# Joint Q/K projection in one matmul pair, with Q copied to the upper partitions by DMA, and the semaphores and load order reworked around it

A Trainium2 kernel in raw Bass, reviewed for correctness before it was run.

## The reference

~~~python
import numpy as np
import jax
import jax.numpy as jnp
def _softmax(x, axis=-1):
    return jax.nn.softmax(x, axis=axis)
def _gelu(x):
    return jax.nn.gelu(x, approximate=True)
def _silu(x):
    return jax.nn.silu(x)
def _sigmoid(x):
    return jax.nn.sigmoid(x)
def _layernorm(x, axis=-1, eps=1e-05):
    m = jnp.mean(x, axis=axis, keepdims=True)
    v = jnp.var(x, axis=axis, keepdims=True)
    return (x - m) / jnp.sqrt(v + eps)
def _scatter_add(tgt, idx, src, axis=0):
    return tgt.at[idx].add(src)
def _segment_sum(src, seg, n):
    return jax.ops.segment_sum(src, seg, n)
kernel_name = 'mk_adj_resnorm_d1_adj_r2_9a4d7a'
def setup_inputs(seed: int=0):
    np.random.seed(seed)
    _w = jnp.asarray
    def _rec_inputs():
        import jax
        import jax.numpy as jnp
        _gk = jax.random.key(seed)
        x = -0.0005207 + 1.001 * jax.random.normal(jax.random.fold_in(_gk, 1), (8, 1024, 64), jnp.float32)
        _a = jax.random.bernoulli(jax.random.fold_in(_gk, 2), 0.0078125, (1024, 1024))
        _a = jnp.logical_or(_a, jnp.swapaxes(_a, -1, -2))
        _a = jnp.logical_or(_a, jnp.eye(1024, dtype=bool))
        _af = _a.astype(jnp.float32)
        _af = _af * jax.random.uniform(jax.random.fold_in(_gk, 3), (1024, 1024), jnp.float32, 0.05, 1)
        adj = _af
        return (x, adj)
    x, adj = _rec_inputs()
    def _L0_gnn_setup():
        import jax, jax.numpy as jnp
        import numpy as np
        B, N, C_IN, C_OUT = (16, 1024, 64, 64)
        key = jax.random.key(seed)
        ks = jax.random.split(key, 7)
        scale = 1.0 / np.sqrt(C_IN)
        return {'x': jax.random.normal(ks[0], (B, N, C_IN), dtype=jnp.float32), 'adj': jax.random.uniform(ks[1], (N, N), dtype=jnp.float32), 'Wq': jax.random.normal(ks[2], (C_OUT, C_IN), dtype=jnp.float32) * scale, 'bq': jax.random.normal(ks[3], (C_OUT,), dtype=jnp.float32) * scale, 'Wk': jax.random.normal(ks[4], (C_OUT, C_IN), dtype=jnp.float32) * scale, 'bk': jax.random.normal(ks[5], (C_OUT,), dtype=jnp.float32) * scale, 'Wv': jax.random.normal(ks[6], (C_OUT, C_IN), dtype=jnp.float32) * scale}
    _L0_gnn_all = _L0_gnn_setup()
    _L0_gnn_in = {k: v for k, v in _L0_gnn_all.items() if k in ('Wq', 'bq', 'Wk', 'bk', 'Wv')}
    del _L0_gnn_all
    return {'x': x, 'adj': adj, 'L0_gnn_Wq': _L0_gnn_in['Wq'], 'L0_gnn_bq': _L0_gnn_in['bq'], 'L0_gnn_Wk': _L0_gnn_in['Wk'], 'L0_gnn_bk': _L0_gnn_in['bk'], 'L0_gnn_Wv': _L0_gnn_in['Wv']}
def reference(x, adj, L0_gnn_Wq, L0_gnn_bq, L0_gnn_Wk, L0_gnn_bk, L0_gnn_Wv):
    import jax
    import jax.numpy as jnp
    def _L0_gnn_ref(x, adj, Wq, bq, Wk, bk, Wv):
        import jax, jax.numpy as jnp
        import numpy as np
        B, N, C_IN, C_OUT = (16, 1024, 64, 64)
        Q = jnp.einsum('bnc,oc->bno', x, Wq) + bq
        K = jnp.einsum('bnc,oc->bno', x, Wk) + bk
        V = jnp.einsum('bnc,oc->bno', x, Wv)
        score = jnp.einsum('bnc,bmc->bnm', Q, K)
        score = jax.nn.softmax(score, axis=1)
        score = jnp.einsum('bnm,mc->bnc', score, adj)
        out = jnp.einsum('bnm,bmc->bnc', score, V)
        return out
    x = _layernorm(x + _L0_gnn_ref(x, adj, L0_gnn_Wq, L0_gnn_bq, L0_gnn_Wk, L0_gnn_bk, L0_gnn_Wv), axis=-1)
    return x
_drawn_inputs = setup_inputs
def setup_inputs(seed=0):
    import zlib
    import numpy as np
    out = dict(_drawn_inputs(seed))
    spreads = {}
    factors = {}
    for name, (base, spread) in spreads.items():
        noise = np.random.default_rng([zlib.crc32(name.encode()), seed]).standard_normal(out[name].shape)
        drawn = base * np.exp(spread * noise) if base else spread * noise
        out[name] = jnp.asarray(drawn.astype(out[name].dtype))
    for name, factor in factors.items():
        out[name] = (out[name] * factor).astype(out[name].dtype)
    return out
~~~

## The kernel before

This version passed the check below.

~~~python
from contextlib import ExitStack
import concourse.bass as bass
from concourse import mybir
F32 = mybir.dt.float32
F32R = mybir.dt.float32r
ALU = mybir.AluOpType
ACT = mybir.ActivationFunctionType
AX_X = mybir.AxisListType.X
B, N, C = 8, 1024, 64
P = 128
NCH = N // P
BANK = 512
HALVES = N // BANK
STEPS = NCH // 2
EPS = 1e-5
SCORE_BUFS = 2
Y_BANKS = 2
RAW_ADJ = 2
ADJ_BUFS = 2
HEAD = 2
LOOPED = B - HEAD - 2
LAST = B - 1
HALF_K = NCH // HALVES
def bits(ap):
    return ap.bitcast(F32)
def gnn_resnorm_kernel(nc: bass.Bass, xT, xn, adjT, w_all, out):
    ctx = ExitStack()
    with ctx:
        def sb(name, shape, dt=F32):
            return ctx.enter_context(nc.sbuf_tensor(name, shape, dt))
        def pb(name, shape):
            return ctx.enter_context(nc.psum_tensor(name, shape, F32))
        def sem(name):
            return ctx.enter_context(nc.semaphore(name))
        weights = sb("weights", [P, 3 * P + 2])
        w_raw = weights[:, 0:2 * P].rearrange("p (w c) -> p w c", w=2)
        wv = weights[:, 2 * P:3 * P]
        bias = weights[:, 3 * P:3 * P + 2]
        w_high = sb("w_high", [P, 2, P], F32R)
        w_low = sb("w_low", [P, 2, P], F32R)
        x_raw = sb("x_raw", [P, N])
        x_split = sb("x_split", [P, N], F32R)
        q_high = sb("q_high", [P, 2, N], F32R)
        q_low = sb("q_low", [P, 2, N], F32R)
        k_split = sb("k_split", [P, 2, N], F32R)
        x_nodes = sb("x_nodes", [P, NCH, B * C])
        xn_high = sb("xn_high", [P, NCH, B * C], F32R)
        xn_low = sb("xn_low", [P, NCH, B * C], F32R)
        adj_raw = sb("adj_raw", [P, RAW_ADJ, NCH * P])
        adj_high = sb("adj_high", [P, ADJ_BUFS, NCH * P], F32R)
        adj_low = sb("adj_low", [P, ADJ_BUFS, NCH * P], F32R)
        ax = sb("ax", [P, NCH, B * C])
        ax_scaled = sb("ax_scaled", [P, 2, NCH, C])
        probs = sb("probs", [P, 2, NCH, N])
        neg_max = sb("neg_max", [P, 2, NCH])
        sums = sb("sums", [P, 2, NCH])
        recip = sb("recip", [P, 2, NCH])
        agg = sb("agg", [P, N])
        y = sb("y", [P, NCH, C])
        cent = sb("cent", [P, NCH, C])
        normed = sb("normed", [P, NCH, C])
        stats = sb("stats", [P, NCH, 6])
        moments = sb("moments", [P, NCH, 2])
        var_eps = sb("var_eps", [P, NCH])
        rstd = sb("rstd", [P, NCH])
        neg_half = sb("neg_half", [P, NCH])
        start_mark = sb("start_mark", [P, 16])
        scores = [pb(f"scores{i}", [P, N]) for i in range(SCORE_BUFS)]
        acc = pb("acc", [P, N])
        misc = pb("misc", [P, N])
        xn_split = [sem(f"xn_split{i}") for i in range(4)]
        last_aggregated = [sem(f"last_aggregated{i}") for i in range(HALVES)]
        last_copied = [sem(f"last_copied{i}") for i in range(HALVES)]
        last_mixed = [sem(f"last_mixed{i}") for i in range(HALVES)]
        last_added = [sem(f"last_added{i}") for i in range(HALVES)]
        last_stats = [sem(f"last_stats{i}") for i in range(HALVES)]
        last_moments = [sem(f"last_moments{i}") for i in range(HALVES)]
        last_var = [sem(f"last_var{i}") for i in range(HALVES)]
        last_deviation = [sem(f"last_deviation{i}") for i in range(HALVES)]
        last_rstd = [sem(f"last_rstd{i}") for i in range(HALVES)]
        last_centered = [sem(f"last_centered{i}") for i in range(HALVES)]
        last_normalized = [sem(f"last_normalized{i}") for i in range(HALVES)]
        w_landed = sem("w_landed")
        x_landed = sem("x_landed")
        xn_landed = [sem(f"xn_landed{i}") for i in range(4)]
        adj_landed = [sem(f"adj_landed{i}") for i in range(RAW_ADJ)]
        out_stored = sem("out_stored")
        q_projected = sem("q_projected")
        k_projected = sem("k_projected")
        scores_ready = sem("scores_ready")
        ax_ready = sem("ax_ready")
        aggregated = sem("aggregated")
        mixed = sem("mixed")
        w_rounded = sem("w_rounded")
        x_rounded = sem("x_rounded")
        xn_rounded = [sem(f"xn_rounded{i}") for i in range(4)]
        adj_rounded = sem("adj_rounded")
        q_rounded = sem("q_rounded")
        k_rounded = sem("k_rounded")
        exp_done = sem("exp_done")
        agg_copied = sem("agg_copied")
        w_split = sem("w_split")
        q_split = sem("q_split")
        k_split_done = sem("k_split_done")
        max_done = sem("max_done")
        ax_copied = sem("ax_copied")
        recip_done = sem("recip_done")
        residual_added = sem("residual_added")
        stats_done = sem("stats_done")
        moments_done = sem("moments_done")
        var_done = sem("var_done")
        rstd_done = sem("rstd_done")
        constant_set = sem("constant_set")
        x_split_done = sem("x_split_done")
        adj_split = sem("adj_split")
        ax_divided = sem("ax_divided")
        centered = sem("centered")
        normalized = sem("normalized")
        XN_PARTS = len(xn_landed)
        XN_K = NCH // XN_PARTS
        FROM_ONE = (k_split_done, residual_added, agg_copied, scores_ready, mixed, centered,
                    aggregated, normalized, out_stored)
        def after(count):
            return count + 1
        def exp_count(batch, chunks):
            return batch * NCH + (chunks + SCORE_BUFS)
        def ax_count(group):
            return group + (1 + Y_BANKS)
        def half_k(h):
            return slice(h * HALF_K, (h + 1) * HALF_K)
        block = ctx.enter_context(nc.Block())
        @block.sync
        def _(sp):
            def load_x(batch):
                for half in range(2):
                    sp.dma_start(x_raw[half * C:(half + 1) * C, :], xT[batch]).then_inc(x_landed, 16)
            def load_adj(j):
                if j >= RAW_ADJ:
                    sp.wait_ge(adj_split, j - RAW_ADJ + 1)
                sp.dma_start(adj_raw[:, j % RAW_ADJ, :], adjT[j]).then_inc(adj_landed[j % RAW_ADJ], 16)
            load_x(0)
            for part in range(XN_PARTS):
                ks = slice(part * XN_K, (part + 1) * XN_K)
                sp.dma_start(x_nodes[:, ks, :], xn[:, ks, :]).then_inc(xn_landed[part], 16)
            for j in range(NCH):
                load_adj(j)
                x_ahead = {1: 1, 3: 2, 5: 3}.get(j)
                if x_ahead:
                    sp.wait_ge(x_split_done, x_ahead)
                    load_x(x_ahead)
            def store(b):
                sp.wait_ge(normalized, after(b + 1))
                sp.dma_start(out[b], normed[:, :, :]).then_inc(out_stored, 16)
            with sp.Fori(0, LOOPED // 2) as i:
                for par in range(2):
                    b = i * 2 + par
                    sp.wait_ge(x_split_done, b + HEAD + 2)
                    load_x(b + HEAD + 2)
                    store(b)
            for b in range(LOOPED, LAST):
                store(b)
            for h in range(HALVES):
                sp.wait_ge(last_normalized[h], 1)
                sp.dma_start(out[LAST][:, h * HALF_K * C:(h + 1) * HALF_K * C],
                             normed[:, half_k(h), :]).then_inc(out_stored, 16)
            sp.wait_ge(out_stored, after(16 * (LAST + HALVES)))
        @block.tensor
        def _(pe):
            def project(batch, w, into):
                pe.wait_ge(x_split_done, batch + 1)
                for h in range(HALVES):
                    if w == 0:
                        pe.wait_ge(k_split_done, after(batch * HALVES))
                        done = q_projected
                    else:
                        if into is misc:
                            pe.wait_ge(q_split, batch * HALVES + (h + 1))
                        done = k_projected
                    cols = slice(h * BANK, (h + 1) * BANK)
                    nc.tensor.matmul(into[:, cols], w_high[:, w, :], x_split[:, cols],
                                     start=True, stop=False)
                    nc.tensor.matmul(into[:, cols], w_low[:, w, :], x_split[:, cols],
                                     start=False, stop=True).then_inc(done, 1)
            def score(batch, par, u):
                if u == 0:
                    pe.wait_ge(q_split, batch * HALVES + HALVES)
                    pe.wait_ge(k_split_done, after(batch * HALVES + HALVES))
                for s in range(2):
                    j = 2 * u + s
                    pe.wait_ge(exp_done, exp_count(batch, j + 1 - SCORE_BUFS))
                    for h in range(HALVES):
                        cols = slice(h * BANK, (h + 1) * BANK)
                        keys = k_split[:, par, j * P:(j + 1) * P]
                        nc.tensor.matmul(scores[s][:, cols], keys, q_high[:, par, cols],
                                         start=True, stop=False)
                        last = nc.tensor.matmul(scores[s][:, cols], keys, q_low[:, par, cols],
                                                start=False, stop=True)
                    last.then_inc(scores_ready, 1)
            def adj_times_x(group, u):
                pe.wait_ge(adj_split, group + 1)
                if group < Y_BANKS:
                    pe.wait_ge(k_split_done, after(group + 1))
                pe.wait_ge(ax_copied, group + 1)
                rows = acc[:, (u % Y_BANKS) * BANK:(u % Y_BANKS + 1) * BANK]
                a, b = adj_high[:, u % ADJ_BUFS, :], adj_low[:, u % ADJ_BUFS, :]
                for k in range(NCH):
                    if group == 0 and k % XN_K == 0:
                        pe.wait_ge(xn_split[k // XN_K], 1)
                    ms = slice(k * P, (k + 1) * P)
                    nc.tensor.matmul(rows, a[:, ms], xn_high[:, k, :], start=(k == 0), stop=False)
                    nc.tensor.matmul(rows, a[:, ms], xn_low[:, k, :], start=False, stop=False)
                    last = nc.tensor.matmul(rows, b[:, ms], xn_high[:, k, :], start=False,
                                            stop=(k == NCH - 1))
                last.then_inc(ax_ready, 1)
            def aggregate(b, par, u, into):
                if u == 0:
                    pe.wait_ge(ax_divided, b + 1)
                    pe.wait_ge(exp_done, exp_count(b, NCH))
                    if into is acc:
                        pe.wait_ge(agg_copied, after(b))
                for h in range(HALVES):
                    for s in range(2):
                        last = nc.tensor.matmul(
                            into[s * C:(s + 1) * C, h * BANK:(h + 1) * BANK],
                            ax_scaled[:, par, 2 * u + s, :],
                            probs[:, par, 2 * u + s, h * BANK:(h + 1) * BANK],
                            start=(u == 0), stop=(u == STEPS - 1))
                    if into is not acc and u == STEPS - 1:
                        last.then_inc(last_aggregated[h], 1)
                if into is acc:
                    last.then_inc(aggregated, 1)
            def mix(ks, done):
                for k in ks:
                    last = nc.tensor.matmul(misc[:, k * P:(k + 1) * P], agg[:, k * P:(k + 1) * P],
                                            wv, start=True, stop=True)
                last.then_inc(done, 1)
            pe.wait_ge(w_split, 1)
            project(0, 0, misc)
            project(0, 1, acc)
            score(0, 0, 0)
            for b in range(HEAD):
                for u in range(STEPS):
                    adj_times_x(b * STEPS + u, u)
                    if u == 0:
                        project(b + 1, 0, misc)
                    if u == 1:
                        project(b + 1, 1, misc)
                    ahead = b * STEPS + u + 1
                    if ahead < HEAD * STEPS - 1:
                        score(ahead // STEPS, ahead // STEPS, ahead % STEPS)
            score(HEAD - 1, HEAD - 1, STEPS - 1)
            pe.wait_ge(ax_copied, ax_count(NCH - 1))
            def batch(b, par, scoring, projecting):
                for u in range(STEPS):
                    aggregate(b, par, u, acc)
                    if projecting and u == 0:
                        pe.wait_ge(residual_added, after(b))
                        project(b + HEAD + 1, 0, misc)
                    if projecting and u == 2:
                        project(b + HEAD + 1, 1, misc)
                    if scoring:
                        score(b + HEAD, par, u)
                if projecting:
                    pe.wait_ge(k_split_done, after((b + HEAD + 2) * HALVES))
                else:
                    pe.wait_ge(residual_added, after(b))
                pe.wait_ge(agg_copied, after(b + 1))
                mix(range(NCH), mixed)
            with pe.Fori(0, LOOPED // 2) as i:
                for par in range(2):
                    batch(i * 2 + par, par, True, True)
            for b in range(LOOPED, LAST - 1):
                batch(b, b % 2, b + HEAD < B, b + HEAD + 1 < B)
            for u in range(STEPS):
                aggregate(LAST - 1, (LAST - 1) % 2, u, acc)
            for u in range(STEPS):
                aggregate(LAST, LAST % 2, u, scores[0])
                if u == 1:
                    pe.wait_ge(residual_added, after(LAST - 1))
                    pe.wait_ge(agg_copied, after(LAST))
                    mix(range(NCH), mixed)
            pe.wait_ge(residual_added, after(LAST))
            for h in range(HALVES):
                pe.wait_ge(last_copied[h], 1)
                mix(range(h * HALF_K, (h + 1) * HALF_K), last_mixed[h])
        @block.scalar
        def _(act):
            act.dma_start(weights[:, :], w_all).then_inc(w_landed, 16)
            def round_x(batch):
                act.wait_ge(x_landed, batch * 32 + 32)
                if not isinstance(batch, int) or batch > 0:
                    act.wait_ge(k_projected, batch * HALVES)
                nc.scalar.activation(x_split[:, :], x_raw[:, :], ACT.Copy).then_inc(x_rounded, 1)
            def round_q(batch, par):
                for h in range(HALVES):
                    cols = slice(h * BANK, (h + 1) * BANK)
                    act.wait_ge(q_projected, batch * HALVES + (h + 1))
                    if not isinstance(batch, int) or batch > 1:
                        act.wait_ge(scores_ready, after((batch - 1) * NCH))
                    nc.scalar.activation(q_high[:, par, cols], misc[:, cols], ACT.Identity,
                                         bias=bias[:, 0:1]).then_inc(q_rounded, 1)
            def round_k(batch, par, source):
                for h in range(HALVES):
                    cols = slice(h * BANK, (h + 1) * BANK)
                    act.wait_ge(k_projected, batch * HALVES + (h + 1))
                    nc.scalar.activation(k_split[:, par, cols], source[:, cols], ACT.Identity,
                                         bias=bias[:, 1:2]).then_inc(k_rounded, 1)
            def round_xn(part):
                act.wait_ge(xn_landed[part], 16)
                ks = slice(part * XN_K, (part + 1) * XN_K)
                nc.scalar.activation(xn_high[:, ks, :], x_nodes[:, ks, :], ACT.Copy).then_inc(xn_rounded[part], 1)
            def round_adj(group):
                act.wait_ge(adj_landed[group % RAW_ADJ], 16 * (group // RAW_ADJ + 1))
                act.wait_ge(ax_copied, group + 1)
                nc.scalar.activation(adj_high[:, group % ADJ_BUFS, :], adj_raw[:, group % RAW_ADJ, :],
                                     ACT.Copy).then_inc(adj_rounded, 1)
            def exps(batch, par, u, aggregating=None):
                if aggregating is not None:
                    act.wait_ge(aggregated, after(aggregating * STEPS + (u + 1)))
                for s in range(2):
                    j = 2 * u + s
                    act.wait_ge(max_done, batch * NCH + (j + 1))
                    nc.scalar.activation(probs[:, par, j, :], scores[s][:, :], ACT.Exp,
                                         bias=neg_max[:, par, j:j + 1],
                                         accum_out=sums[:, par, j:j + 1]).then_inc(exp_done, 1)
            act.wait_ge(w_landed, 16)
            nc.scalar.activation(w_high[:, :, :], w_raw, ACT.Copy).then_inc(w_rounded, 1)
            round_x(0)
            round_xn(0)
            round_q(0, 0)
            round_xn(2)
            round_k(0, 0, acc)
            round_xn(3)
            round_adj(0)
            exps(0, 0, 0)
            round_adj(1)
            round_x(1)
            for b in range(HEAD):
                for u in range(STEPS):
                    if b * STEPS + u + 2 < NCH:
                        round_adj(b * STEPS + u + 2)
                    if u == 0:
                        round_q(b + 1, (b + 1) % 2)
                    if u == 1:
                        round_k(b + 1, (b + 1) % 2, misc)
                    if u == 2:
                        round_x(b + 2)
                    ahead = b * STEPS + u + 1
                    if ahead < HEAD * STEPS - 1:
                        exps(ahead // STEPS, ahead // STEPS, ahead % STEPS)
            exps(HEAD - 1, HEAD - 1, STEPS - 1)
            def batch(b, par, scoring, projecting, splitting):
                for u in range(STEPS):
                    if u == STEPS - 1:
                        act.wait_ge(aggregated, after(b * STEPS + STEPS))
                        act.wait_ge(mixed, after(b))
                        nc.scalar.activation(agg[:, :], acc[:, :], ACT.Copy).then_inc(agg_copied, 1)
                    if projecting and u == 0:
                        round_q(b + HEAD + 1, 1 - par)
                    if projecting and u == 2:
                        round_k(b + HEAD + 1, 1 - par, misc)
                    if splitting and u == 3:
                        round_x(b + HEAD + 2)
                    if scoring:
                        exps(b + HEAD, par, u, b)
            with act.Fori(0, LOOPED // 2) as i:
                for par in range(2):
                    batch(i * 2 + par, par, True, True, True)
            for b in range(LOOPED, LAST):
                batch(b, b % 2, b + HEAD < B, b + HEAD + 1 < B, b + HEAD + 2 < B)
            act.wait_ge(last_aggregated[0], 1)
            act.wait_ge(mixed, after(LAST))
            nc.scalar.activation(agg[:, 0:BANK], scores[0][:, 0:BANK], ACT.Copy).then_inc(last_copied[0], 1)
            for h in range(HALVES):
                act.wait_ge(last_var[h], 1)
                nc.scalar.activation(rstd[:, half_k(h)], var_eps[:, half_k(h)],
                                     ACT.Sqrt).then_inc(last_deviation[h], 1)
        @block.vector
        def _(dve):
            starts = [exp_done] * SCORE_BUFS + [ax_copied] * Y_BANKS + list(FROM_ONE)
            for n, semaphore in enumerate(starts):
                nc.vector.memset(start_mark[:, n:n + 1], 0.0).then_inc(semaphore, 1)
            def split_q(batch, par):
                for h in range(HALVES):
                    cols = slice(h * BANK, (h + 1) * BANK)
                    dve.wait_ge(q_rounded, batch * HALVES + (h + 1))
                    nc.vector.scalar_tensor_tensor(
                        out=q_low[:, par, cols], in0=misc[:, cols], scalar=bias[:, 0:1],
                        in1=bits(q_high[:, par, cols]), op0=ALU.add, op1=ALU.subtract).then_inc(q_split, 1)
            def split_k(batch, par, source):
                for h in range(HALVES):
                    cols = slice(h * BANK, (h + 1) * BANK)
                    dve.wait_ge(k_rounded, batch * HALVES + (h + 1))
                    nc.vector.scalar_tensor_tensor(
                        out=k_split[C:P, par, cols], in0=source[C:P, cols], scalar=bias[C:P, 1:2],
                        in1=bits(k_split[C:P, par, cols]), op0=ALU.add, op1=ALU.subtract).then_inc(k_split_done, 1)
            def maxima(batch, par, u):
                for s in range(2):
                    j = 2 * u + s
                    dve.wait_ge(scores_ready, after(batch * NCH + (j + 1)))
                    nc.vector.tensor_reduce(neg_max[:, par, j:j + 1], scores[s][:, :], AX_X, ALU.max,
                                            negate=True).then_inc(max_done, 1)
            def reciprocals(batch, par):
                dve.wait_ge(exp_done, exp_count(batch, NCH))
                nc.vector.reciprocal(recip[:, par, :], sums[:, par, :]).then_inc(recip_done, 1)
            def residual_and_moments(b):
                dve.wait_ge(mixed, after(b + 1))
                dve.wait_ge(centered, after(b))
                nc.vector.tensor_tensor(y[:, :, :], misc[:, :].rearrange("p (k c) -> p k c", k=NCH)[:, :, 0:C],
                                        x_nodes[:, :, bass.ds(b * C, C)], ALU.add).then_inc(residual_added, 1)
                dve.wait_ge(residual_added, after(b + 1))
                for k in range(NCH):
                    last = nc.vector.bn_stats(stats[:, k, :], y[:, k, :])
                last.then_inc(stats_done, 1)
                dve.wait_ge(stats_done, b + 1)
                nc.vector.memset(start_mark[:, 0:1], 0.0)
                for k in range(NCH):
                    last = nc.vector.bn_aggr(moments[:, k, :], stats[:, k, :])
                last.then_inc(moments_done, 1)
                dve.wait_ge(moments_done, b + 1)
                dve.wait_ge(normalized, after(b))
                nc.vector.tensor_scalar(var_eps[:, :], moments[:, :, 1], EPS, None, ALU.add).then_inc(var_done, 1)
            def split_x(batch):
                dve.wait_ge(x_rounded, batch + 1)
                nc.vector.tensor_tensor(x_split[C:P, :], x_raw[C:P, :], bits(x_split[C:P, :]),
                                        ALU.subtract).then_inc(x_split_done, 1)
            def split_xn(part):
                ks = slice(part * XN_K, (part + 1) * XN_K)
                dve.wait_ge(xn_rounded[part], 1)
                nc.vector.tensor_tensor(xn_low[:, ks, :], x_nodes[:, ks, :], bits(xn_high[:, ks, :]),
                                        ALU.subtract).then_inc(xn_split[part], 1)
            dve.wait_ge(w_rounded, 1)
            nc.vector.tensor_tensor(w_low[:, :, :], w_raw, bits(w_high[:, :, :]), ALU.subtract).then_inc(w_split, 1)
            split_x(0)
            dve.wait_ge(xn_landed[1], 16)
            ks = slice(XN_K, 2 * XN_K)
            nc.vector.tensor_copy(xn_high[:, ks, :], x_nodes[:, ks, :]).then_inc(xn_rounded[1], 1)
            split_xn(1)
            split_q(0, 0)
            split_k(0, 0, acc)
            split_xn(3)
            maxima(0, 0, 0)
            split_x(1)
            for b in range(HEAD):
                for u in range(STEPS):
                    group = b * STEPS + u
                    dve.wait_ge(ax_ready, group + 1)
                    nc.vector.tensor_copy(ax[:, group, :],
                                          acc[:, (u % Y_BANKS) * BANK:(u % Y_BANKS + 1) * BANK]).then_inc(ax_copied, 1)
                    ahead = group + 1
                    if ahead < HEAD * STEPS - 1:
                        maxima(ahead // STEPS, ahead // STEPS, ahead % STEPS)
                    if ahead == HEAD * STEPS - 1:
                        reciprocals(0, 0)
                    if u == 0:
                        split_q(b + 1, (b + 1) % 2)
                    if u == 1:
                        split_k(b + 1, (b + 1) % 2, misc)
                    if u == 2:
                        split_x(b + 2)
            maxima(HEAD - 1, HEAD - 1, STEPS - 1)
            def batch(b, par, scoring, projecting, following):
                if following:
                    reciprocals(b + 1, 1 - par)
                for u in range(STEPS):
                    if scoring:
                        maxima(b + HEAD, par, u)
                    if projecting and u == 0:
                        split_q(b + HEAD + 1, 1 - par)
                    if projecting and u == 2:
                        split_k(b + HEAD + 1, 1 - par, misc)
                residual_and_moments(b)
            with dve.Fori(0, LOOPED // 2) as i:
                for par in range(2):
                    batch(i * 2 + par, par, True, True, True)
            for b in range(LOOPED, LAST):
                batch(b, b % 2, b + HEAD < B, b + HEAD + 1 < B, b + 1 < B)
            dve.wait_ge(last_aggregated[1], 1)
            dve.wait_ge(mixed, after(LAST))
            nc.vector.tensor_copy(agg[:, BANK:N], scores[0][:, BANK:N]).then_inc(last_copied[1], 1)
            dve.wait_ge(centered, after(LAST))
            for h in range(HALVES):
                ks = half_k(h)
                dve.wait_ge(last_mixed[h], 1)
                nc.vector.tensor_tensor(y[:, ks, :], misc[:, :].rearrange("p (k c) -> p k c", k=NCH)[:, ks, 0:C],
                                        x_nodes[:, ks, LAST * C:B * C], ALU.add).then_inc(last_added[h], 1)
                dve.wait_ge(last_added[h], 1)
                for k in range(h * HALF_K, (h + 1) * HALF_K):
                    last = nc.vector.bn_stats(stats[:, k, :], y[:, k, :])
                last.then_inc(last_stats[h], 1)
                dve.wait_ge(last_stats[h], 1)
                for k in range(h * HALF_K, (h + 1) * HALF_K):
                    last = nc.vector.bn_aggr(moments[:, k, :], stats[:, k, :])
                last.then_inc(last_moments[h], 1)
                dve.wait_ge(last_moments[h], 1)
                dve.wait_ge(normalized, after(LAST))
                nc.vector.tensor_scalar(var_eps[:, ks], moments[:, ks, 1], EPS, None, ALU.add).then_inc(last_var[h], 1)
            dve.wait_ge(out_stored, after(16 * LAST))
            for h in range(HALVES):
                ks = half_k(h)
                dve.wait_ge(last_deviation[h], 1)
                nc.vector.reciprocal(recip[:, 0, ks], rstd[:, ks]).then_inc(last_rstd[h], 1)
                dve.wait_ge(last_rstd[h], 1)
                dve.wait_ge(last_centered[h], 1)
                nc.vector.tensor_tensor(normed[:, ks, :], cent[:, ks, :],
                                        recip[:, 0, ks].unsqueeze(2).broadcast_to([P, HALF_K, C]),
                                        ALU.mult).then_inc(last_normalized[h], 1)
        @block.gpsimd
        def _(pool):
            def split_x(batch):
                pool.wait_ge(x_rounded, batch + 1)
                nc.gpsimd.tensor_tensor(x_split[C:P, :], x_raw[C:P, :], bits(x_split[C:P, :]),
                                        ALU.subtract).then_inc(x_split_done, 1)
                pool.wait_ge(x_split_done, batch + 1)
            def divide_ax(b, par):
                pool.wait_ge(recip_done, b + 1)
                nc.gpsimd.tensor_tensor(ax_scaled[:, par, :, :], ax[:, :, bass.ds(b * C, C)],
                                        recip[:, par, :].unsqueeze(2).broadcast_to([P, NCH, C]),
                                        ALU.mult).then_inc(ax_divided, 1)
            def center(b):
                pool.wait_ge(moments_done, b + 1)
                pool.wait_ge(normalized, after(b))
                nc.gpsimd.tensor_tensor(cent[:, :, :], y[:, :, :],
                                        moments[:, :, 0:1].broadcast_to([P, NCH, C]),
                                        ALU.subtract).then_inc(centered, 1)
            def normalize(b):
                pool.wait_ge(var_done, b + 1)
                nc.gpsimd.tensor_tensor(rstd[:, :], var_eps[:, :], neg_half[:, :], ALU.pow).then_inc(rstd_done, 1)
                pool.wait_ge(rstd_done, b + 1)
                pool.wait_ge(centered, after(b + 1))
                pool.wait_ge(out_stored, after(b * 16))
                nc.gpsimd.tensor_tensor(normed[:, :, :], cent[:, :, :],
                                        rstd[:, :].unsqueeze(2).broadcast_to([P, NCH, C]),
                                        ALU.mult).then_inc(normalized, 1)
            nc.gpsimd.memset(neg_half[:, :], -0.5).then_inc(constant_set, 1)
            pool.wait_ge(constant_set, 1)
            for part in range(0, XN_PARTS, 2):
                pool.wait_ge(xn_rounded[part], 1)
                ks = slice(part * XN_K, (part + 1) * XN_K)
                nc.gpsimd.tensor_tensor(xn_low[:, ks, :], x_nodes[:, ks, :], bits(xn_high[:, ks, :]),
                                        ALU.subtract).then_inc(xn_split[part], 1)
            for j in range(NCH):
                pool.wait_ge(adj_rounded, j + 1)
                nc.gpsimd.tensor_tensor(adj_low[:, j % ADJ_BUFS, :], adj_raw[:, j % RAW_ADJ, :],
                                        bits(adj_high[:, j % ADJ_BUFS, :]), ALU.subtract).then_inc(adj_split, 1)
            pool.wait_ge(ax_copied, ax_count(NCH - 1))
            divide_ax(0, 0)
            def batch(b, par, splitting, following):
                if following:
                    pool.wait_ge(aggregated, after(b * STEPS))
                    divide_ax(b + 1, 1 - par)
                if splitting:
                    pool.wait_ge(ax_divided, b + 2)
                    split_x(b + HEAD + 2)
                center(b)
                normalize(b)
            with pool.Fori(0, LOOPED // 2) as i:
                for par in range(2):
                    batch(i * 2 + par, par, True, True)
            for b in range(LOOPED, LAST):
                batch(b, b % 2, b + HEAD + 2 < B, b + 1 < B)
            for h in range(HALVES):
                ks = half_k(h)
                pool.wait_ge(last_moments[h], 1)
                pool.wait_ge(normalized, after(LAST))
                nc.gpsimd.tensor_tensor(cent[:, ks, :], y[:, ks, :],
                                        moments[:, ks, 0:1].broadcast_to([P, HALF_K, C]),
                                        ALU.subtract).then_inc(last_centered[h], 1)
def kernel(x, adj, L0_gnn_Wq, L0_gnn_bq, L0_gnn_Wk, L0_gnn_bk, L0_gnn_Wv):
    import numpy as np
    import concourse.bacc as bacc
    from concourse.bass_utils import run_bass_kernel_spmd
    def laid(a):
        return np.ascontiguousarray(a)
    def twice(a):
        return np.tile(a, (2, 2))
    x, adj = np.asarray(x), np.asarray(adj)
    arrays = {
        "xT": laid(x.transpose(0, 2, 1)),
        "xn": laid(x.reshape(B, NCH, P, C).transpose(2, 1, 0, 3).reshape(P, NCH, B * C)),
        "adjT": laid(adj.reshape(NCH, P, NCH, P).transpose(0, 3, 2, 1).reshape(NCH, P, NCH * P)),
        "w_all": laid(np.hstack([twice(np.asarray(w).T) for w in (L0_gnn_Wq, L0_gnn_Wk, L0_gnn_Wv)]
                                + [np.tile(np.asarray(v).reshape(C, 1), (2, 1)) for v in (L0_gnn_bq, L0_gnn_bk)])),
    }
    nc = bacc.Bacc("TRN2", target_bir_lowering=False, num_devices=1)
    args = [nc.dram_tensor(name, a.shape, mybir.dt.from_np(a.dtype), kind="ExternalInput").ap()
            for name, a in arrays.items()]
    out = nc.dram_tensor("out", (B, P, NCH * C), F32, kind="ExternalOutput").ap()
    gnn_resnorm_kernel(nc, *args, out)
    r = run_bass_kernel_spmd(nc, [arrays], core_ids=[0])
    got = r.results[0]["out"]
    return laid(got.reshape(B, P, NCH, C).transpose(0, 2, 1, 3).reshape(B, N, C))
~~~

## The change

The Q and K weights are packed side by side, so one pair of matmuls per half gives Q on partitions 0-63 and K on 64-127 of `misc`. This halves the projection work and frees `acc` from the first K projection. ScalarE and VectorE then round and split only the 64 partitions that hold each operand, with the low part of K written to the lower half of `k_split`. The sync engine copies `q_high` and `q_low` to the upper partitions by SBUF-to-SBUF DMA, and the score matmuls wait on a per-parity semaphore for both copies.

~~~diff
--- before.py
+++ after.py
@@ -31,14 +31,14 @@
         def pb(name, shape):
             return ctx.enter_context(nc.psum_tensor(name, shape, F32))
         def sem(name):
             return ctx.enter_context(nc.semaphore(name))
-        weights = sb("weights", [P, 3 * P + 2])
-        w_raw = weights[:, 0:2 * P].rearrange("p (w c) -> p w c", w=2)
-        wv = weights[:, 2 * P:3 * P]
-        bias = weights[:, 3 * P:3 * P + 2]
-        w_high = sb("w_high", [P, 2, P], F32R)
-        w_low = sb("w_low", [P, 2, P], F32R)
+        weights = sb("weights", [P, 2 * P + 1])
+        w_raw = weights[:, 0:P]
+        wv = weights[:, P:2 * P]
+        bias = weights[:, 2 * P:2 * P + 1]
+        w_high = sb("w_high", [P, P], F32R)
+        w_low = sb("w_low", [P, P], F32R)
         x_raw = sb("x_raw", [P, N])
         x_split = sb("x_split", [P, N], F32R)
         q_high = sb("q_high", [P, 2, N], F32R)
         q_low = sb("q_low", [P, 2, N], F32R)
@@ -83,11 +83,11 @@
         w_landed = sem("w_landed")
         x_landed = sem("x_landed")
         xn_landed = [sem(f"xn_landed{i}") for i in range(4)]
         adj_landed = [sem(f"adj_landed{i}") for i in range(RAW_ADJ)]
+        q_doubled = [sem(f"q_doubled{i}") for i in range(2)]
         out_stored = sem("out_stored")
-        q_projected = sem("q_projected")
-        k_projected = sem("k_projected")
+        projected = sem("projected")
         scores_ready = sem("scores_ready")
         ax_ready = sem("ax_ready")
         aggregated = sem("aggregated")
         mixed = sem("mixed")
@@ -141,50 +141,62 @@
             load_x(0)
             for part in range(XN_PARTS):
                 ks = slice(part * XN_K, (part + 1) * XN_K)
                 sp.dma_start(x_nodes[:, ks, :], xn[:, ks, :]).then_inc(xn_landed[part], 16)
-            for j in range(NCH):
+            def double_q(batch, par):
+                sp.wait_ge(q_rounded, batch * HALVES + HALVES)
+                sp.dma_start(bits(q_high[C:P, par, :]), bits(q_high[0:C, par, :])).then_inc(q_doubled[par], 16)
+                sp.wait_ge(q_split, batch * HALVES + HALVES)
+                sp.dma_start(bits(q_low[C:P, par, :]), bits(q_low[0:C, par, :])).then_inc(q_doubled[par], 16)
+            load_adj(0)
+            load_adj(1)
+            double_q(0, 0)
+            sp.wait_ge(x_split_done, 1)
+            load_x(1)
+            load_adj(2)
+            sp.wait_ge(x_split_done, 2)
+            load_x(2)
+            double_q(1, 1)
+            for j in range(3, 6):
                 load_adj(j)
-                x_ahead = {1: 1, 3: 2, 5: 3}.get(j)
-                if x_ahead:
-                    sp.wait_ge(x_split_done, x_ahead)
-                    load_x(x_ahead)
+            sp.wait_ge(x_split_done, 3)
+            load_x(3)
+            load_adj(6)
+            double_q(2, 0)
+            load_adj(7)
             def store(b):
                 sp.wait_ge(normalized, after(b + 1))
                 sp.dma_start(out[b], normed[:, :, :]).then_inc(out_stored, 16)
             with sp.Fori(0, LOOPED // 2) as i:
                 for par in range(2):
                     b = i * 2 + par
                     sp.wait_ge(x_split_done, b + HEAD + 2)
                     load_x(b + HEAD + 2)
+                    double_q(b + HEAD + 1, 1 - par)
                     store(b)
             for b in range(LOOPED, LAST):
+                if b + HEAD + 1 < B:
+                    double_q(b + HEAD + 1, 1 - b % 2)
                 store(b)
             for h in range(HALVES):
                 sp.wait_ge(last_normalized[h], 1)
                 sp.dma_start(out[LAST][:, h * HALF_K * C:(h + 1) * HALF_K * C],
                              normed[:, half_k(h), :]).then_inc(out_stored, 16)
             sp.wait_ge(out_stored, after(16 * (LAST + HALVES)))
         @block.tensor
         def _(pe):
-            def project(batch, w, into):
+            def project(batch):
                 pe.wait_ge(x_split_done, batch + 1)
+                pe.wait_ge(k_split_done, after(batch * HALVES))
                 for h in range(HALVES):
-                    if w == 0:
-                        pe.wait_ge(k_split_done, after(batch * HALVES))
-                        done = q_projected
-                    else:
-                        if into is misc:
-                            pe.wait_ge(q_split, batch * HALVES + (h + 1))
-                        done = k_projected
                     cols = slice(h * BANK, (h + 1) * BANK)
-                    nc.tensor.matmul(into[:, cols], w_high[:, w, :], x_split[:, cols],
+                    nc.tensor.matmul(misc[:, cols], w_high[:, :], x_split[:, cols],
                                      start=True, stop=False)
-                    nc.tensor.matmul(into[:, cols], w_low[:, w, :], x_split[:, cols],
-                                     start=False, stop=True).then_inc(done, 1)
+                    nc.tensor.matmul(misc[:, cols], w_low[:, :], x_split[:, cols],
+                                     start=False, stop=True).then_inc(projected, 1)
             def score(batch, par, u):
                 if u == 0:
-                    pe.wait_ge(q_split, batch * HALVES + HALVES)
+                    pe.wait_ge(q_doubled[par], (batch - par) * 16 + 32)
                     pe.wait_ge(k_split_done, after(batch * HALVES + HALVES))
                 for s in range(2):
                     j = 2 * u + s
                     pe.wait_ge(exp_done, exp_count(batch, j + 1 - SCORE_BUFS))
@@ -197,10 +209,8 @@
                                                 start=False, stop=True)
                     last.then_inc(scores_ready, 1)
             def adj_times_x(group, u):
                 pe.wait_ge(adj_split, group + 1)
-                if group < Y_BANKS:
-                    pe.wait_ge(k_split_done, after(group + 1))
                 pe.wait_ge(ax_copied, group + 1)
                 rows = acc[:, (u % Y_BANKS) * BANK:(u % Y_BANKS + 1) * BANK]
                 a, b = adj_high[:, u % ADJ_BUFS, :], adj_low[:, u % ADJ_BUFS, :]
                 for k in range(NCH):
@@ -234,18 +244,15 @@
                     last = nc.tensor.matmul(misc[:, k * P:(k + 1) * P], agg[:, k * P:(k + 1) * P],
                                             wv, start=True, stop=True)
                 last.then_inc(done, 1)
             pe.wait_ge(w_split, 1)
-            project(0, 0, misc)
-            project(0, 1, acc)
+            project(0)
             score(0, 0, 0)
             for b in range(HEAD):
                 for u in range(STEPS):
                     adj_times_x(b * STEPS + u, u)
                     if u == 0:
-                        project(b + 1, 0, misc)
-                    if u == 1:
-                        project(b + 1, 1, misc)
+                        project(b + 1)
                     ahead = b * STEPS + u + 1
                     if ahead < HEAD * STEPS - 1:
                         score(ahead // STEPS, ahead // STEPS, ahead % STEPS)
             score(HEAD - 1, HEAD - 1, STEPS - 1)
@@ -254,11 +261,9 @@
                 for u in range(STEPS):
                     aggregate(b, par, u, acc)
                     if projecting and u == 0:
                         pe.wait_ge(residual_added, after(b))
-                        project(b + HEAD + 1, 0, misc)
-                    if projecting and u == 2:
-                        project(b + HEAD + 1, 1, misc)
+                        project(b + HEAD + 1)
                     if scoring:
                         score(b + HEAD, par, u)
                 if projecting:
                     pe.wait_ge(k_split_done, after((b + HEAD + 2) * HALVES))
@@ -288,24 +293,24 @@
             act.dma_start(weights[:, :], w_all).then_inc(w_landed, 16)
             def round_x(batch):
                 act.wait_ge(x_landed, batch * 32 + 32)
                 if not isinstance(batch, int) or batch > 0:
-                    act.wait_ge(k_projected, batch * HALVES)
+                    act.wait_ge(projected, batch * HALVES)
                 nc.scalar.activation(x_split[:, :], x_raw[:, :], ACT.Copy).then_inc(x_rounded, 1)
             def round_q(batch, par):
                 for h in range(HALVES):
                     cols = slice(h * BANK, (h + 1) * BANK)
-                    act.wait_ge(q_projected, batch * HALVES + (h + 1))
+                    act.wait_ge(projected, batch * HALVES + (h + 1))
                     if not isinstance(batch, int) or batch > 1:
                         act.wait_ge(scores_ready, after((batch - 1) * NCH))
-                    nc.scalar.activation(q_high[:, par, cols], misc[:, cols], ACT.Identity,
-                                         bias=bias[:, 0:1]).then_inc(q_rounded, 1)
-            def round_k(batch, par, source):
+                    nc.scalar.activation(q_high[0:C, par, cols], misc[0:C, cols], ACT.Identity,
+                                         bias=bias[0:C, :]).then_inc(q_rounded, 1)
+            def round_k(batch, par):
                 for h in range(HALVES):
                     cols = slice(h * BANK, (h + 1) * BANK)
-                    act.wait_ge(k_projected, batch * HALVES + (h + 1))
-                    nc.scalar.activation(k_split[:, par, cols], source[:, cols], ACT.Identity,
-                                         bias=bias[:, 1:2]).then_inc(k_rounded, 1)
+                    act.wait_ge(projected, batch * HALVES + (h + 1))
+                    nc.scalar.activation(k_split[C:P, par, cols], misc[C:P, cols], ACT.Identity,
+                                         bias=bias[C:P, :]).then_inc(k_rounded, 1)
             def round_xn(part):
                 act.wait_ge(xn_landed[part], 16)
                 ks = slice(part * XN_K, (part + 1) * XN_K)
                 nc.scalar.activation(xn_high[:, ks, :], x_nodes[:, ks, :], ACT.Copy).then_inc(xn_rounded[part], 1)
@@ -323,14 +328,14 @@
                     nc.scalar.activation(probs[:, par, j, :], scores[s][:, :], ACT.Exp,
                                          bias=neg_max[:, par, j:j + 1],
                                          accum_out=sums[:, par, j:j + 1]).then_inc(exp_done, 1)
             act.wait_ge(w_landed, 16)
-            nc.scalar.activation(w_high[:, :, :], w_raw, ACT.Copy).then_inc(w_rounded, 1)
+            nc.scalar.activation(w_high[:, :], w_raw, ACT.Copy).then_inc(w_rounded, 1)
             round_x(0)
             round_xn(0)
             round_q(0, 0)
+            round_k(0, 0)
             round_xn(2)
-            round_k(0, 0, acc)
             round_xn(3)
             round_adj(0)
             exps(0, 0, 0)
             round_adj(1)
@@ -341,9 +346,9 @@
                         round_adj(b * STEPS + u + 2)
                     if u == 0:
                         round_q(b + 1, (b + 1) % 2)
                     if u == 1:
-                        round_k(b + 1, (b + 1) % 2, misc)
+                        round_k(b + 1, (b + 1) % 2)
                     if u == 2:
                         round_x(b + 2)
                     ahead = b * STEPS + u + 1
                     if ahead < HEAD * STEPS - 1:
@@ -356,10 +361,10 @@
                         act.wait_ge(mixed, after(b))
                         nc.scalar.activation(agg[:, :], acc[:, :], ACT.Copy).then_inc(agg_copied, 1)
                     if projecting and u == 0:
                         round_q(b + HEAD + 1, 1 - par)
-                    if projecting and u == 2:
-                        round_k(b + HEAD + 1, 1 - par, misc)
+                    if projecting and u == 1:
+                        round_k(b + HEAD + 1, 1 - par)
                     if splitting and u == 3:
                         round_x(b + HEAD + 2)
                     if scoring:
                         exps(b + HEAD, par, u, b)
@@ -384,16 +389,16 @@
                 for h in range(HALVES):
                     cols = slice(h * BANK, (h + 1) * BANK)
                     dve.wait_ge(q_rounded, batch * HALVES + (h + 1))
                     nc.vector.scalar_tensor_tensor(
-                        out=q_low[:, par, cols], in0=misc[:, cols], scalar=bias[:, 0:1],
-                        in1=bits(q_high[:, par, cols]), op0=ALU.add, op1=ALU.subtract).then_inc(q_split, 1)
-            def split_k(batch, par, source):
+                        out=q_low[0:C, par, cols], in0=misc[0:C, cols], scalar=bias[0:C, :],
+                        in1=bits(q_high[0:C, par, cols]), op0=ALU.add, op1=ALU.subtract).then_inc(q_split, 1)
+            def split_k(batch, par):
                 for h in range(HALVES):
                     cols = slice(h * BANK, (h + 1) * BANK)
                     dve.wait_ge(k_rounded, batch * HALVES + (h + 1))
                     nc.vector.scalar_tensor_tensor(
-                        out=k_split[C:P, par, cols], in0=source[C:P, cols], scalar=bias[C:P, 1:2],
+                        out=k_split[0:C, par, cols], in0=misc[C:P, cols], scalar=bias[C:P, :],
                         in1=bits(k_split[C:P, par, cols]), op0=ALU.add, op1=ALU.subtract).then_inc(k_split_done, 1)
             def maxima(batch, par, u):
                 for s in range(2):
                     j = 2 * u + s
@@ -429,16 +434,16 @@
                 dve.wait_ge(xn_rounded[part], 1)
                 nc.vector.tensor_tensor(xn_low[:, ks, :], x_nodes[:, ks, :], bits(xn_high[:, ks, :]),
                                         ALU.subtract).then_inc(xn_split[part], 1)
             dve.wait_ge(w_rounded, 1)
-            nc.vector.tensor_tensor(w_low[:, :, :], w_raw, bits(w_high[:, :, :]), ALU.subtract).then_inc(w_split, 1)
+            nc.vector.tensor_tensor(w_low[:, :], w_raw, bits(w_high[:, :]), ALU.subtract).then_inc(w_split, 1)
             split_x(0)
             dve.wait_ge(xn_landed[1], 16)
             ks = slice(XN_K, 2 * XN_K)
             nc.vector.tensor_copy(xn_high[:, ks, :], x_nodes[:, ks, :]).then_inc(xn_rounded[1], 1)
             split_xn(1)
             split_q(0, 0)
-            split_k(0, 0, acc)
+            split_k(0, 0)
             split_xn(3)
             maxima(0, 0, 0)
             split_x(1)
             for b in range(HEAD):
@@ -454,9 +459,9 @@
                         reciprocals(0, 0)
                     if u == 0:
                         split_q(b + 1, (b + 1) % 2)
                     if u == 1:
-                        split_k(b + 1, (b + 1) % 2, misc)
+                        split_k(b + 1, (b + 1) % 2)
                     if u == 2:
                         split_x(b + 2)
             maxima(HEAD - 1, HEAD - 1, STEPS - 1)
             def batch(b, par, scoring, projecting, following):
@@ -466,10 +471,10 @@
                     if scoring:
                         maxima(b + HEAD, par, u)
                     if projecting and u == 0:
                         split_q(b + HEAD + 1, 1 - par)
-                    if projecting and u == 2:
-                        split_k(b + HEAD + 1, 1 - par, misc)
+                    if projecting and u == 1:
+                        split_k(b + HEAD + 1, 1 - par)
                 residual_and_moments(b)
             with dve.Fori(0, LOOPED // 2) as i:
                 for par in range(2):
                     batch(i * 2 + par, par, True, True, True)
@@ -571,17 +576,17 @@
     import concourse.bacc as bacc
     from concourse.bass_utils import run_bass_kernel_spmd
     def laid(a):
         return np.ascontiguousarray(a)
-    def twice(a):
-        return np.tile(a, (2, 2))
     x, adj = np.asarray(x), np.asarray(adj)
     arrays = {
         "xT": laid(x.transpose(0, 2, 1)),
         "xn": laid(x.reshape(B, NCH, P, C).transpose(2, 1, 0, 3).reshape(P, NCH, B * C)),
         "adjT": laid(adj.reshape(NCH, P, NCH, P).transpose(0, 3, 2, 1).reshape(NCH, P, NCH * P)),
-        "w_all": laid(np.hstack([twice(np.asarray(w).T) for w in (L0_gnn_Wq, L0_gnn_Wk, L0_gnn_Wv)]
-                                + [np.tile(np.asarray(v).reshape(C, 1), (2, 1)) for v in (L0_gnn_bq, L0_gnn_bk)])),
+        "w_all": laid(np.hstack([
+            np.tile(np.hstack([np.asarray(L0_gnn_Wq).T, np.asarray(L0_gnn_Wk).T]), (2, 1)),
+            np.tile(np.asarray(L0_gnn_Wv).T, (2, 2)),
+            np.hstack([np.asarray(L0_gnn_bq), np.asarray(L0_gnn_bk)]).reshape(P, 1)])),
     }
     nc = bacc.Bacc("TRN2", target_bir_lowering=False, num_devices=1)
     args = [nc.dram_tensor(name, a.shape, mybir.dt.from_np(a.dtype), kind="ExternalInput").ap()
             for name, a in arrays.items()]
~~~

## The check

The check is the build for the chip, then a run in the instruction-level simulator with its race detector on. The run must end, and the outputs must be finite and agree with the reference within bounds. The ways it can end:

A. it passes
B. a data race: two accesses to the same memory (SBUF, PSUM or DRAM) that nothing orders, a PSUM bank conflict among them
C. a semaphore race: a wait that different increments can meet, or an increment or clear that is not ordered with a wait and can change what the wait sees
D. deadlock or hang: instructions wait on each other for ever, whether the build finds the cycle, the simulator stops, or the run times out
E. NaN or inf turns up in an output or on the way
F. wrong values: finite, but they differ from the reference by more than the check allows
G. a read of memory that was never written or still holds another tile's data, or an access out of bounds
H. the build refuses the kernel: no space, an operand or instruction that the hardware rules do not allow, or a check of the builder such as low-precision accumulation
I. the chip stops the program with an error

## The review, before the run

**Layout and numerics.** `w_all` is 128+128+1 columns, matching `[P, 2 * P + 1]`. Wq.T and Wk.T side by side, stacked twice, contract with the high and low rows of `x_split`. Output rows 0-63 are therefore Q and rows 64-127 are K, and `bias` follows the same order. The low part of K is now in rows 0-63 and the high part in 64-127. With Q identical in both halves, the score is still (k_low + k_high)·(q_high + q_low). Safe.

**`q_doubled` counts.** Each batch adds 32 to its parity's semaphore. `(batch - par) * 16 + 32` gives 32 for batches 0 and 1, 64 for 2 and 3, and 128 for 6 and 7. Doublings run 0, 1, 2 in the head, 3..6 in the loop and 7 at `b = 4`. Both DMAs are needed to reach each threshold. The next pair on that parity starts only after `q_rounded`, which follows `scores_ready` of the earlier batch. No early satisfaction.

**Reuse of `q_high`/`q_low`.** `round_q` waits for `after((batch - 1) * NCH)`, so every score through batch-2 is finished. Those scores waited on `q_doubled`, so the old copies have landed. `split_q` and both DMAs follow `q_rounded`. The lower-half writes also reach PE through `k_split_done`, because `split_k` follows `split_q` on VectorE. Safe.

**Reuse of `k_split`.** `round_k` follows `projected` of its batch, which PE issues after all scores of batch-2. Safe.

**`misc`.** `project` waits `k_split_done` for all earlier batches. That increment follows `split_q`, `round_q`, `round_k` and `split_k`. In the loop it also waits `residual_added`. `mix` waits `after((b + HEAD + 2) * HALVES)`, so the new K is consumed first. Safe.

**`acc`.** K(0) no longer lands there, so dropping the `k_split_done` wait from `adj_times_x` is right.

**SP order and deadlock.**
- `double_q(0,0)` needs project(0) and comes before anything that depends on score(0).
- `load_adj(2)` needs `adj_split` 1, from `round_adj(0)`, which runs before the first `exps`.
- `load_x(2)` needs split_x(1), after maxima(0,0,0); score(0) already has its copy.
- `double_q(1,1)` needs `round_adj(2)`, `load_x(1)` and project(1); all are supplied earlier.
- `double_q(2,0)` needs `round_adj(6)`, and `load_adj(6)` is issued just before it. `load_adj(7)` is first needed by `round_adj(7)`, after `round_q(2)`.
- In the loop, `double_q(b+3)` precedes `store(b)`, and its copy is first used in PE batch b+1. No cycle.

**Operand rules.** In `split_k` the SBUF input and the scalar both start at partition 64; `in0` is PSUM. Only the output starts at 0, and it has no input to match. Safe.

**PSUM banks.** ScalarE's `round_k(h)` reads `misc[C:P, cols]` and may overlap VectorE's `split_q(h)` on `misc[0:C, cols]`. In the preamble and the `Fori` loop nothing orders them. They share a bank but use quadrants 2-3 against 0-1. The Trainium skill's "PSUM — Partial Sum Buffer" says accesses to different quadrants of one bank do not collide. It passes by that rule; a check per whole bank would object.

**Least trusted place.** `sp.dma_start(bits(q_high[C:P, par, :]), bits(q_high[0:C, par, :]))` writes, as float32, bytes that the score matmul consumes as F32R. The bitcast on both sides avoids a dtype-casting DMA, which the skill's "DMA: Bandwidth & Descriptors" allows only from GpSimd. The copied bits are already rounded, so values are right. The residual risk is a build rule that demands an F32R producer for every writer of such an operand. Nothing shown states that rule.

A 0.60, B 0.12, C 0.03, D 0.04, E 0.01, F 0.03, G 0.02, H 0.14, I 0.01
Forecast: A

## The result

The version passed the check.

## An earlier try

An earlier version of this change failed with a semaphore race:

~~~text
SemaphoreRace: SP (I-141) increments semaphore 134:q_doubled from 128 to 144 and is not ordered after PE (I-644)'s wait for it >= 128, which can be met by SP (I-116) (incremented it to 112), SP (I-118) (incremented it to 128) and also by SP (I-118) (incremented it to 128) and this update: on hardware the wait may pass after either.
~~~

From that version to this one:

~~~diff
--- before.py
+++ after.py
@@ -84,7 +84,7 @@
         x_landed = sem("x_landed")
         xn_landed = [sem(f"xn_landed{i}") for i in range(4)]
         adj_landed = [sem(f"adj_landed{i}") for i in range(RAW_ADJ)]
-        q_doubled = sem("q_doubled")
+        q_doubled = [sem(f"q_doubled{i}") for i in range(2)]
         out_stored = sem("out_stored")
         projected = sem("projected")
         scores_ready = sem("scores_ready")
@@ -144,9 +144,9 @@
                 sp.dma_start(x_nodes[:, ks, :], xn[:, ks, :]).then_inc(xn_landed[part], 16)
             def double_q(batch, par):
                 sp.wait_ge(q_rounded, batch * HALVES + HALVES)
-                sp.dma_start(bits(q_high[C:P, par, :]), bits(q_high[0:C, par, :])).then_inc(q_doubled, 16)
+                sp.dma_start(bits(q_high[C:P, par, :]), bits(q_high[0:C, par, :])).then_inc(q_doubled[par], 16)
                 sp.wait_ge(q_split, batch * HALVES + HALVES)
-                sp.dma_start(bits(q_low[C:P, par, :]), bits(q_low[0:C, par, :])).then_inc(q_doubled, 16)
+                sp.dma_start(bits(q_low[C:P, par, :]), bits(q_low[0:C, par, :])).then_inc(q_doubled[par], 16)
             load_adj(0)
             load_adj(1)
             double_q(0, 0)
@@ -195,7 +195,7 @@
                                      start=False, stop=True).then_inc(projected, 1)
             def score(batch, par, u):
                 if u == 0:
-                    pe.wait_ge(q_doubled, batch * 32 + 32)
+                    pe.wait_ge(q_doubled[par], (batch - par) * 16 + 32)
                     pe.wait_ge(k_split_done, after(batch * HALVES + HALVES))
                 for s in range(2):
                     j = 2 * u + s
~~~

## Why

**The shared semaphore in the earlier try.** That version waited `pe.wait_ge(q_doubled, batch * 32 + 32)` on one semaphore. The reported threshold, 128, is 3·32+32, so the wait belongs to batch 3. Its pair of copies goes from 96 to 112 and 128. The update from 128 to 144 is the first copy of batch 4.

PE order shows why nothing separates the two. In `batch(b, ...)` at `u == 0`, `project(b + HEAD + 1)` comes before `score(b + HEAD, par, u)`. With b = 1, project(4) precedes the wait inside score(3). ScalarE may then run round_q(4), whose guard `after((batch - 1) * NCH)` is 25 and covers only the scores of batches 0 to 2. SP can therefore issue batch 4's high copy before PE has passed batch 3's wait. SP never waits for its own copies, so batch 3's low copy may still be in flight, and on a chip increments of both could fill the count.

**Two semaphores.** The next update on batch 3's semaphore is now batch 5's. SP issues it after `sp.wait_ge(q_rounded, batch * HALVES + HALVES)`, and round_q(5) waits for `scores_ready` ≥ 33, which means all of batches 0 to 3. PE raised batch 3's share of that count after its wait for batch 3. The thresholds fit: `(batch - par) * 16 + 32` is 64 for batch 3, and its two copies take that semaphore from 32 to 48 and 64. Both copies are needed, so their order within the pair does not matter. The diff between the two tries changes only this semaphore, so it decides the point.

**Reuse of `q_high` and `q_low`.** The same `scores_ready` guard protects the data. Scores of batch-2 have finished before `round_q` writes that parity, and `split_q` and both copies follow `q_rounded`.

**Reuse of `k_split`.** `round_k(batch)` waits for `projected` of its own batch. PE issues that projection after every score of batch-2.

**`misc`.** `project` waits `pe.wait_ge(k_split_done, after(batch * HALVES))` before its matmuls. VectorE raises this in `split_k`, after `split_q` on the same queue and after `round_q` and `round_k` through their counts. Where batch b projects, its `mix` waits for `after((b + HEAD + 2) * HALVES)`, which includes the K just projected. By reading, that wait is not the sole guard here: PE's `score` at `u == 3` waits for the exp of chunk 4, whose maximum VectorE computes after `split_k` at `u == 1`.

**Order on SP.** ScalarE runs round_adj(6) before round_q(2). SP issues `load_adj(6)` and only then `double_q(2, 0)`. If those two lines were exchanged, SP would wait for `q_rounded` ≥ 6. ScalarE, earlier in its own order, would wait for adjacency group 6, which SP had not loaded. Neither could move (not run).

**Shared PSUM bank.** `round_k` reads `misc[C:P, cols]` while `split_q` may read `misc[0:C, cols]`, and in the preamble and in `batch` no wait orders them. They use quadrants 2-3 and 0-1. The Trainium skill's "PSUM — Partial Sum Buffer" reports that different quadrants of one bank run clean. The pass is consistent with that rule, but it does not show whether the two reads ever overlapped in the run.

**Build.** The copies into F32R tiles through `bits(...)` were accepted. The earlier try already reached the race detector with the same copies.

**Not settled.** No run leaves out one of the other waits, so their necessity rests on reading. Neither the margin against the reference nor any speed is shown.

## On a chip

The pass leaves open the ScalarE and VectorE reads of one `misc` bank at once, though the skill page "PSUM — Partial Sum Buffer" measured different quadrants of one bank as clean on trn2. Nothing shown compares the simulator's F32R rounding with the chip's, so the accuracy of the split products there is open. Time on the chip is open too.

## The review in hindsight

The forecast was right. The step that decided it was the `q_doubled` paragraph: "The next pair on that parity starts only after `q_rounded`, which follows `scores_ready` of the earlier batch." That is the ordering the earlier try lacked on its single semaphore, and the numbers 32, 64 and 128 are correct.

The review did not say why one semaphore would fail. PE runs project(b+3) before score(b+2), so the next batch's high copy can be issued before the current wait. The version under review did not need that argument.

The two doubts were placed sensibly. The F32R copy got a share of H and the shared bank a share of B, each with its reason, and neither led to a failure. The bank paragraph names the preamble and the `Fori` loop as unordered. Leaving out the head loop was right: `round_adj` at `u == 1` there waits for an `ax_copied` count that VectorE raises after `split_q`, and `round_k` follows it on ScalarE. The unrolled batch 4 after the `Fori` is unordered like the loop; the quadrant argument covers it equally.

## What to carry to other kernels

When a DMA copy is added between a producer and a consumer, check whether the copy for the next batch can be issued before the consumer's wait for the current one. If it can, and nothing makes the issuing engine wait for the current copies to land first, one running count can be met by the wrong increments. Give each in-flight slot its own semaphore, as the skill's "DMA: Bandwidth & Descriptors" advises, and show that the next increment on that slot is ordered after the last wait on it. Where one queue both loads inputs and waits for results, check that every load those results need is issued before that wait.
